# A change to a kernel

A Trainium2 kernel in raw Bass. Each change is traced through the code before it is run; then its result is given, and at the end why.

## The inputs

From the reference program:

~~~python
kernel_name = 'mk_decoder_postln_d1_seqx_r8_ff77a2'
~~~

The reference program's inputs, by name, type and shape:

~~~text
x: float32 [128, 64, 128]
ctx_1024: float32 [128, 64, 128]
L0_attn_W_in: float32 [384, 128]
L0_attn_W_out: float32 [128, 128]
L0_attn_ln_g: float32 [128]
L0_attn_ln_b: float32 [128]
L0_xattn_ln1_g: float32 [128]
L0_xattn_ln1_b: float32 [128]
L0_xattn_ln2_g: float32 [128]
L0_xattn_ln2_b: float32 [128]
L0_xattn_Wq: float32 [128, 1024]
L0_xattn_Wkv: float32 [128, 2048]
L0_xattn_Wo: float32 [1024, 128]
L0_ffn_W1: float32 [8, 128, 512]
L0_ffn_b1: float32 [8, 512]
L0_ffn_W2: float32 [8, 512, 128]
L0_ffn_b2: float32 [8, 128]
L0_ffn_Wg: float32 [128, 8]
L0_ffn_bg: float32 [8]
~~~

## The kernel

This version passes the check below. Parts that the changes do not touch are left out, as marked.

~~~python
import concourse.bass as bass
from concourse import mybir
from contextlib import ExitStack
FFN_ROWS = 256
def ffn_tiles(tokens, experts):
    return (2 * tokens + experts * (FFN_ROWS - 1)) // FFN_ROWS
def decoder_layer(nc, x, ctx_in, w_in, w_out, ln_g, ln_b, ln1_g, ln1_b, ln2_g, ln2_b,
                  w_q, w_kv, w_o, expert_w, w_g, b_g, rot_cos, rot_sin, batch_of, eye,
                  before, expert_ids, region_base, row_ids, tile_ids, x_rows, y_rows, out):
    F32 = mybir.dt.float32
    BF16 = mybir.dt.bfloat16
    I32 = mybir.dt.int32
# ... lines 13 to 16 left out
    B, S, D = x.shape
    P = 128
# ... lines 19 to 26 left out
    ROT = D // 2
# ... lines 28 to 49 left out
    FIRST_IN = HALF_TILES + RING + X_SLOTS - 1
    SUM_AT = [FIRST_IN - 5 + 3 * g for g in range(HALF_GROUPS)]
    QS_SCALE = 1.0 / HD ** 0.5
    x_t = x.rearrange("(t b) s d -> t (b s) d", b=BT)
    ctx_t = ctx_in.rearrange("(t b) s d -> t (b s) d", b=BT)
    out_z = out.rearrange("(t b) s d -> t (b s) d", b=BT)
    ctx = ExitStack()
    with ctx:
        def sb(name, shape, dt=F32):
            return ctx.enter_context(nc.sbuf_tensor(name, shape, dt))
        def pb(name):
            return ctx.enter_context(nc.psum_tensor(name, [P, 512], F32))
        def sem(name):
            return ctx.enter_context(nc.semaphore(name))
        ident = sb("ident", [P, P])
        cosb = sb("cosb", [P, ROT])
        sinb = sb("sinb", [P, ROT])
        member = sb("member", [P, BT])
        m_half = sb("m_half", [P, ZT])
        gcol = sb("gcol", [P, 1])
        bcol = sb("bcol", [P, 1])
        g_ctx = sb("g_ctx", [P, 1])
# ... lines 72 to 78 stand in the diff
        value_w = sb("value_w", [P, H, D])
        win_raw = sb("win_raw", [P, 3, D])
        wout_raw = sb("wout_raw", [P, D])
        wq_raw = sb("wq_raw", [P, H * HD])
        wkv_raw = sb("wkv_raw", [P, 2 * H * HD])
        wo_raw = sb("wo_raw", [P, H // 2, D])
        wqT = sb("wqT", [P, H // 2, D])
        wkT = sb("wkT", [P, H // 2, D])
        wvT = sb("wvT", [P, H // 2, D])
        X_RING = 4
        x_raw = sb("x_raw", [P, X_RING, D])
        c_raw = sb("c_raw", [P, X_RING, D])
        st_in = sb("st_in", [P, 2, 2, 6])
        mv_in = sb("mv_in", [P, 2, 2, 2])
        ve_in = sb("ve_in", [P, 2, 2])
# ... lines 94 to 100 stand in the diff
        se_qk = sb("se_qk", [P, 2, 2])
        rs_qk = sb("rs_qk", [P, 2, 2])
        turned = sb("turned", [P, 2, 2, ROT])
        kv_prod = sb("kv_prod", [P, 2, D])
        k_pick = sb("k_pick", [P, 2, BT])
        yT = sb("yT", [P, 2, P])
        z1 = sb("z1", [P, 2, D])
        st_z1 = sb("st_z1", [P, 2, 6])
        mv_z1 = sb("mv_z1", [P, 2, 2])
        ve_z1 = sb("ve_z1", [P, 2, 2])
        rs_z1 = sb("rs_z1", [P, 2, 2])
        l_hat = sb("l_hat", [P, 2, D])
        KV_RING = 4
        kv_hi = sb("kv_hi", [P, KV_RING, BT, D], F32R)
        kv_lo = sb("kv_lo", [P, KV_RING, BT, D], F32R)
        kvT = sb("kvT", [P, 4, 4, S])
        lT_hi = sb("lT_hi", [P, 2, 2, P], F32R)
        lT_lo = sb("lT_lo", [P, 2, 2, P], F32R)
        u_sb = sb("u_sb", [P, 2, 2 * BT, H, S])
        tT = sb("tT", [P, 2, H, P])
        z2 = sb("z2", [P, 2, D])
        st_z2 = sb("st_z2", [P, 2, 6])
# ... lines 123 to 215 left out
        def A_QKV(j):
            return chain_bank(j)[:, 0:3 * D]
        def A_XT(j):
            return chain_bank(j)[:, 384:512]
# ... lines 220 to 230 left out
        F_XT = ps_u[:, 0:T]
        F_H = [ps_s, [ps_pT, ps_a]]
        F_Y = [ps_t[:, 0:TB * D], ps_o[:, 0:TB * D]]
        def KVT(j):
            return (ps_pT if 2 <= j < 4 else ps_u)[:, 0:BT * P]
        def U_BANK(n):
            return ps_t if n < 8 and n % 2 else ps_u
        s_norm = sem("s_norm")
        s_rot = sem("s_rot")
        s_lat = sem("s_lat")
        s_gate = sem("s_gate")
        s_place = sem("s_place")
        s_ident = sem("s_ident")
        s_win = sem("s_win")
        s_wq = sem("s_wq")
        s_wk = sem("s_wk")
        s_wv = sem("s_wv")
        s_wo = sem("s_wo")
        half_set = sem("half_set")
        win_kept = sem("win_kept")
        prep_ps = sem("prep_ps")
        prep_act = sem("prep_act")
# ... lines 253 to 260 stand in the diff
        x2T_ps x2T_done gate_ps logits_done gexp_done top_done top_at_done den_i_done
# ... lines 262 to 269 stand in the diff
         x2_done, x2T_ps, x2T_done, gate_ps, logits_done, gexp_done,
         top_done, top_at_done, den_i_done, weight_done, atf_done, picked_done, mask_done, seen_done, rows_kept,
         rids_kept, rank_ps, pos_all_done, pos_sel_done, pos_f_done, pos_done, pad_ready, tab,
         tab_ready, f_xT_ps, f_x_upper_done, f_xT_done, f_w_upper_done, f_w1_hi_done, f_w1_lo_done, f_h_ps, f_h_done, f_y_ps, f_yb_done, f_id_done, f_y_done, e_sum_done, e_z_done, e_stats,
         e_moments, e_eps, e_rstd, e_nm_done, e_out_done) = [sem(n) for n in names]
        s_out = [sem(f"s_out{q}") for q in range(RING)]
        x_routed = [sem("x_routed0"), sem("x_routed1")]
        PAD_RING = 4
        pad_filled = [sem(f"pad_filled{q}") for q in range(PAD_RING)]
        dump_filled = sem("dump_filled")
        f_in = [sem(f"f_in{q}") for q in range(X_SLOTS)]
        fw_in = [sem(f"fw_in{q}") for q in range(W_RING)]
        y_routed = [sem(f"y_routed{q}") for q in range(RING)]
        e_in = [sem(f"e_in{q}") for q in range(RING)]
        def count(n):
            return max(n, 0) if isinstance(n, int) else n
        def settle(eng):
            eng.nop(nofuse=True)
        def periods(eng, period):
            for t in range(NT):
                period(t, t % 4)
        def on(t, lag):
            return not isinstance(t, int) or 0 <= t + lag < NT
# ... lines 293 to 298 left out
        banks = [ps_s[0], ps_s[1], ps_pT, ps_b, ps_t]
        BANKS = len(banks)
# ... lines 301 to 313 left out
        def job_bank(at):
            if at < EARLY:
                return banks[at % BANKS]
            return ps_t if at == EARLY + 1 else ps_o
        def prep_kept(at):
            if at in DVE_JOBS:
                return prep_dve, DVE_JOBS.index(at) + 1
            return prep_act, ACT_JOBS.index(at) + 1
        block = ctx.enter_context(nc.Block())
        @block.sync
        def _(sp):
            def load(j):
                q = j % X_RING
                sp.wait_ge(z1_done, count(j - (X_RING - 1)))
                sp.wait_ge(c_hat_done, count(j - (X_RING - 1)))
# ... lines 329 to 344 left out
            pad_rows = pad_row[:].rearrange("p (o d) -> p o d", o=1).to_broadcast([P, TB, ROW])
# ... lines 346 to 349 left out
            def clear(n):
                q = n % PAD_RING
                sp.wait_ge(pad_filled[q], 16 * (n // PAD_RING))
                sp.dma_start(regions[n * P:(n + 1) * P], pad_row[:].rearrange("p (o d) -> p o d", o=1).to_broadcast([P, E, ROW])
# ... lines 354 to 414 left out
        def _(pool):
# ... lines 416 to 426 left out
            pool.dma_start(bg_sb[:], b_g.rearrange("(o d) -> o d", o=1).to_broadcast([P, E])).then_inc(s_gate, 16)
            def rstd(var, ve, rs, eps, moments, n_moments, eps_done, rstd_done, j):
                pool.wait_ge(moments, n_moments)
                nc.gpsimd.tensor_tensor(ve, var, eps[:, 0:var.shape[-1]], ALU.add).then_inc(eps_done, 1)
                pool.wait_ge(eps_done, j + 1)
                nc.gpsimd.tensor_tensor(rs, ve, m_half[:, 0:rs.shape[-1]], ALU.pow).then_inc(rstd_done, 1)
            def scale(t, k):
# ... lines 434 to 436 left out
                nc.gpsimd.tensor_tensor(
                    probs_n[:, sl], probs[:, sl],
                    inv_sum[:, sl, :].rearrange("p (u o) -> p u o", o=1).to_broadcast([P, UP, P]),
                    ALU.mult).then_inc(p_done, 1)
            def route(j, q, sl):
                pool.wait_ge(rows_kept, j + 1)
                pool.wait_ge(rids_kept, j + 1)
                pool.wait_ge(weight_done, j + 1)
                pool.wait_ge(pos_done, j + 1)
                pool.wait_ge(pad_filled[j % PAD_RING], 16 * (j // PAD_RING + 1))
                settle(pool)
                pool.indirect_dma_start(
                    out=x_rows, out_offset=bass.IndirectOffsetOnAxis(ap=pos_i[:, q, sl:sl + 1].bitcast(U32), axis=0),
                    in_=routed[:, q, sl], in_offset=None, bounds_check=E * CAP - 1,
                    oob_is_err=False).then_inc(x_routed[q], 16)
            def in_rstds(j):
                q = j % 2
                rstd(mv_in[:, q, :, 1], ve_in[:, q], rs_in[:, q], eps_ln, in_moments, 2 * j + 2, in_eps, in_rstd, j)
            def z1_rstds(j):
                q = j % 2
                rstd(mv_z1[:, q, 1:2].to_broadcast([P, 2]), ve_z1[:, q], rs_z1[:, q], eps_x1, z1_moments, j + 1, z1_eps, z1_rstd, j)
            def qk_rstds(j):
                q = j % 2
                rstd(ss_qk[:, q], se_qk[:, q], rs_qk[:, q], eps_l2, sq_done, 2 * j + 2, qk_eps, qk_rstd, j)
# ... lines 461 to 466 stand in the diff
                pool.wait_ge(kvT_ps, count(j - 1))
                nc.gpsimd.tensor_scalar(c_hat[:, q], c_raw[:, j % X_RING], mv_in[:, q, 1, 0:1], rs_in[:, q, 1:2],
                                        ALU.subtract, ALU.mult).then_inc(c_hat_done, 1)
            def latent_hat(j):
                q = j % 2
                pool.wait_ge(z1_rstd, j + 1)
                nc.gpsimd.tensor_scalar(l_hat[:, q], z1[:, q], mv_z1[:, q, 0:1], rs_z1[:, q, 1:2],
                                        ALU.subtract, ALU.mult).then_inc(l_hat_done, 1)
            def period(t, c):
                p = c % 2
                for k in range(UNITS):
                    if k == 0 and on(t, -2):
                        z2_rstds(t - 2)
                    if on(t, 0):
                        scale(t, k)
                    if k == 0 and on(t, 5):
                        in_rstds(t + 5)
                    if k == 0 and on(t, 4):
                        z1_rstds(t + 4)
                    if k == 1 and on(t, 5):
# ... lines 487 to 492 stand in the diff
                        route(t - 4, p, 0)
                    if k == 1 and on(t, -5):
                        route(t - 5, 1 - p, 1)
            pool.wait_ge(half_set, 7)
            in_rstds(0)
# ... lines 498 to 505 stand in the diff
            z1_rstds(1)
# ... lines 507 to 513 stand in the diff
            latent_hat(2)
# ... lines 515 to 520 stand in the diff
            def result_out(i):
                q = i % RING
                pool.wait_ge(f_y_done, TB * (i + 1))
                pool.wait_ge(f_id_done, i + 1)
                for b in range(TB):
                    settle(pool)
                    pool.indirect_dma_start(
                        out=y_rows, out_offset=bass.IndirectOffsetOnAxis(ap=f_id[:, q, b:b + 1].bitcast(U32), axis=0),
                        in_=f_y[:, q, b], in_offset=None, bounds_check=2 * N - 1, oob_is_err=False).then_inc(y_routed[q], 16)
            def sum_rows(g, parts):
                q = g % RING
                pool.wait_ge(e_in[q], 16 * (g // RING + 1))
                pool.wait_ge(e_out_done, count(ZT * g - ZT * (RING - 1)))
                nc.gpsimd.tensor_tensor(e_z[q][:, 0:parts], e_y[:, q, 0, 0:parts], e_y[:, q, 1, 0:parts],
                                        ALU.add).then_inc(e_sum_done, 1)
            def out_rstds(g):
                q = g % RING
                rstd(e_mv[:, q, :, 1], e_ve[:, q], e_rs[:, q], eps_out, e_moments, ZT * (g + 1), e_eps, e_rstd, g)
            z2_rstds(NT - 2)
            route(NT - 5, (NT - 5) % 2, 1)
            for sl in range(2):
                route(NT - 4, NT % 2, sl)
            for i in range(NF):
# ... lines 544 to 550 left out
                    for j in range(NT - 2, NT):
                        for sl in range(2):
                            route(j, j % 2, sl)
                if i in SUM_AT:
                    sum_rows(SUM_AT.index(i), ZT)
                if i - 1 in SUM_AT:
                    out_rstds(SUM_AT.index(i - 1))
            for g in range(HALF_GROUPS, NZ):
                sum_rows(g, ZT // 2)
                if g > HALF_GROUPS:
                    out_rstds(g - 1)
            out_rstds(NZ - 1)
        @block.scalar
        def _(act):
            act.dma_start(win_raw[:], w_in.rearrange("(c p) d -> p c d", p=P)).then_inc(s_win, 16)
            act.dma_start(wout_raw[:], w_out).then_inc(s_win, 16)
            act.dma_start(gcol[:], ln_g.rearrange("(p o) -> p o", o=1)).then_inc(s_norm, 16)
            act.dma_start(bcol[:], ln_b.rearrange("(p o) -> p o", o=1)).then_inc(s_norm, 16)
            act.dma_start(cosb[:], rot_cos).then_inc(s_rot, 16)
            act.dma_start(sinb[:], rot_sin).then_inc(s_rot, 16)
            act.dma_start(member[:], batch_of).then_inc(s_rot, 16)
            def keep_prepared(at):
                kind, g, dst = jobs[at]
# ... lines 574 to 580 stand in the diff
                elif kind == "m":
                    nc.scalar.activation(heads_of(g, score_hi[:]), bank[:].rearrange("p (c d) -> p c d", c=4), ACT.Copy,
                                         scale=QS_SCALE).then_inc(prep_act, 1)
                else:
# ... lines 585 to 591 stand in the diff
                act.wait_ge(qkv_ps, j + 1)
                act.wait_ge(sq_done, 2 * j)
                nc.scalar.activation(qkv[:, q], A_QKV(j), ACT.Copy).then_inc(qkv_done, 1)
                for i in range(2):
                    nc.scalar.activation(sq_junk[:, i], A_QKV(j)[:, i * D:(i + 1) * D], ACT.Square,
                                         accum_out=ss_qk[:, q, i:i + 1]).then_inc(sq_done, 1)
            def keep_kvT(j):
                own = j % 4
                act.wait_ge(kvT_ps, j + 1)
                l_part, c_part = (KVT(j)[:, i * P:(i + 1) * P].rearrange("p (b s) -> p b s", b=BT) for i in range(2))
                nc.scalar.activation(kvT[:, own, 0:4:2], l_part, ACT.Identity, scale=g_lat[:, 0:1],
                                     bias=b_lat[:, 0:1]).then_inc(kvT_done, 1)
                nc.scalar.activation(lT_hi[:, own // 2, own % 2], KVT(j)[:, 0:P], ACT.Identity, scale=g_lat[:, 0:1],
                                     bias=b_lat[:, 0:1]).then_inc(kvT_done, 1)
                nc.scalar.activation(kvT[:, own, 1:4:2], c_part, ACT.Identity, scale=g_ctx[:, 0:1],
                                     bias=b_ctx[:, 0:1]).then_inc(kvT_done, 1)
            def keep_rows(j):
                act.wait_ge(kv_ps, j + 1)
                act.wait_ge(t_ps, count(4 * (j - 3)))
                nc.scalar.activation(kv_hi[:, j % KV_RING], KV_BACK.rearrange("p (b d) -> p b d", b=BT),
                                     ACT.Copy).then_inc(kv_hi_done, 1)
            def keep_u(n):
                h, pair = 2 * (n % 8), n // 8 % 2
                act.wait_ge(u_ps, n + 1)
                nc.scalar.activation(u_sb[:, pair, :, h:h + 2, :].rearrange("p n h s -> p h n s"),
                                     U_BANK(n)[:].rearrange("p (h n s) -> p h n s", h=2, s=S), ACT.Copy).then_inc(u_done, 1)
# ... lines 618 to 625 left out
            def round_pT(t, k):
# ... lines 627 to 629 left out
                nc.scalar.activation(pT_hi[:, ss], ps_pT[:], ACT.Copy).then_inc(pT_hi_done, 1)
            def keep_t(t, k, p):
# ... lines 632 to 636 left out
                nc.scalar.activation(tT[:, pp, hf * HH:(hf + 1) * HH, b * S:(b + 1) * S],
                                     ps_t[:].rearrange("p (h q) -> p h q", q=S), ACT.Copy).then_inc(t_done, 1)
# ... lines 639 to 643 left out
            def keep_x2T(j):
                act.wait_ge(x2T_ps, j + 1)
                nc.scalar.activation(x2T[:, j % 2], B_XT, ACT.Copy).then_inc(x2T_done, 1)
            def upper_weights(i):
                act.wait_ge(f_w_upper_done, i + 1)
                nc.scalar.activation(f_w1_hi[:, i % 2], f_w_upper[:, i % 2], ACT.Copy).then_inc(f_w1_hi_done, 1)
# ... lines 650 to 679 left out
            act.wait_ge(s_norm, 32)
# ... lines 681 to 723 left out
            def norm_out(g):
# ... lines 725 to 727 left out
                for c in range(ZT):
                    nc.scalar.activation(e_out[:, q, c], e_z[q][:, c], ACT.Identity, scale=e_rs[:, q, c:c + 1],
# ... lines 730 to 758 left out
        def _(dve):
# ... lines 760 to 766 left out
            def keep_prepared(at):
                kind, g, dst = jobs[at]
                bank = job_bank(at)
                if kind == "m":
                    dve.wait_ge(prep_act, ACT_JOBS.index(at) + 1)
                    nc.vector.scalar_tensor_tensor(heads_of(g, score_lo[:]), bank[:].rearrange("p (c d) -> p c d", c=4), QS_SCALE,
                                                   heads_of(g, score_hi[:]).bitcast(F32), ALU.mult, ALU.subtract).then_inc(prep_dve, 1)
                    return
                dve.wait_ge(prep_ps, at + 1)
                if kind == "t":
                    nc.vector.tensor_copy(dst, bank[:]).then_inc(prep_dve, 1)
                else:
                    nc.vector.tensor_copy(dst, bank[:].rearrange("p (c d) -> p c d", c=4)).then_inc(prep_dve, 1)
            def in_sums(j):
                dve.wait_ge(x_in[j % X_RING], 16 * (j // X_RING + 1))
                settle(dve)
                nc.vector.bn_stats(st_in[:, j % 2, 0], x_raw[:, j % X_RING]).then_inc(in_stats, 1)
                dve.wait_ge(c_in[j % X_RING], 16 * (j // X_RING + 1))
                settle(dve)
                nc.vector.bn_stats(st_in[:, j % 2, 1], c_raw[:, j % X_RING]).then_inc(in_stats, 1)
            def in_mean(j, i):
                dve.wait_ge(in_stats, 2 * j + i + 1)
                settle(dve)
                nc.vector.bn_aggr(mv_in[:, j % 2, i], st_in[:, j % 2, i]).then_inc(in_moments, 1)
            def in_hats(j):
# ... lines 792 to 797 stand in the diff
                pairs = qk(j).rearrange("p w (i two) -> p w i two", two=2)
                trn = turned[:, j % 2].rearrange("p w (i two) -> p w i two", two=2)
                sn = sinb[:].rearrange("p (o i two) -> p o i two", o=1, two=2)
# ... lines 801 to 819 stand in the diff
                dve.wait_ge(at_ps, j + 1)
                for b in range(BT):
                    nc.vector.tensor_scalar(yT[:, j % 2, b * S:(b + 1) * S], A_QT(j)[:, b * S:(b + 1) * S],
                                            A_AT(j)[:, b:b + 1], None, ALU.mult).then_inc(yT_done, 1)
            def z1_sum(j):
                dve.wait_ge(wo_ps, j + 1)
                dve.wait_ge(qk_rstd, j + 1)
                nc.vector.scalar_tensor_tensor(z1[:, j % 2], A_O(j), rs_qk[:, j % 2, 0:1], x_raw[:, j % X_RING], ALU.mult, ALU.add).then_inc(z1_done, 1)
            def z1_sums(j):
                dve.wait_ge(z1_done, j + 1)
                settle(dve)
                nc.vector.bn_stats(st_z1[:, j % 2], z1[:, j % 2]).then_inc(z1_stats, 1)
            def z1_mean(j):
                dve.wait_ge(z1_stats, j + 1)
                settle(dve)
                nc.vector.bn_aggr(mv_z1[:, j % 2], st_z1[:, j % 2]).then_inc(z1_moments, 1)
            def x1_norm(j):
                dve.wait_ge(z1_rstd, j + 1)
                nc.vector.tensor_scalar(rows[:, j % ROWS_RING], z1[:, j % 2], mv_z1[:, j % 2, 0:1], rs_z1[:, j % 2, 0:1],
                                        ALU.subtract, ALU.mult).then_inc(x1_done, 1)
            def rows_low(j):
                dve.wait_ge(kv_hi_done, j + 1)
                nc.vector.tensor_tensor(kv_lo[:, j % KV_RING], KV_BACK.rearrange("p (b d) -> p b d", b=BT),
                                        kv_hi[:, j % KV_RING].bitcast(F32), ALU.subtract).then_inc(kv_lo_done, 1)
            def split_latents(j):
# ... lines 845 to 847 left out
                nc.vector.tensor_tensor(lT_lo[:, pair, l].rearrange("p (b s) -> p b s", s=S), kvT[:, c3, 0:4:2],
                                        lT_hi[:, pair, l].bitcast(F32).rearrange("p (b s) -> p b s", s=S),
                                        ALU.subtract).then_inc(lT_done, 1)
# ... lines 851 to 855 left out
            def keep_counts(n):
                then(nc.vector.tensor_copy(cnt_f[:, n, 0], B_COUNT))
                then(nc.vector.tensor_scalar(cnt_f[:, n, 1], B_COUNT, float(T - 1), None, ALU.add))
# ... lines 859 to 862 left out
            def half_lists():
                then(nc.vector.tensor_copy(list_len[:, 0], nt_f[:, 0, 0]))
                then(nc.vector.tensor_tensor(list_len[:, 1], nt_f[:, 0, 1], nt_f[:, 0, 0], ALU.subtract))
                then(nc.vector.tensor_copy(list_at[:, 1:3], nt_f[:, 0]))
            def list_rows(n, lists):
# ... lines 868 to 870 left out
                then(nc.vector.tensor_tensor_scan(list_end[:, n, 0:m], ones_row[:, 0:m], length, 0.0, ALU.mult, ALU.add))
                then(nc.vector.tensor_tensor(list_off[:, n, 0:m], at, list_end[:, n, 0:m], ALU.subtract))
                then(nc.vector.tensor_tensor(list_off[:, n, 0:m], list_off[:, n, 0:m], length, ALU.add))
                then(nc.vector.scalar_tensor_tensor(list_row[:, n, 0:m].rearrange("p (l e) -> p l e", e=E),
                                                    list_off[:, n, 0:m].rearrange("p (l e) -> p l e", e=E), float(T),
                                                    rbase[:].rearrange("p (o e) -> p o e", o=1).to_broadcast([P, lists, E]),
                                                    ALU.mult, ALU.add))
            def tile_rows(n, m):
                then(nc.vector.tensor_tensor(row_step[:, n, 0:m], list_row[:, n, 1:m + 1], list_row[:, n, 0:m], ALU.subtract))
                then(nc.vector.tensor_scalar(past[0:NF, n, 0:m], list_end[0:NF, n, 0:m], tids[0:NF, 0:1], None, ALU.is_le))
                then(nc.vector.tensor_tensor(past_step[0:NF, n, 0:m], past[0:NF, n, 0:m], row_step[0:NF, n, 0:m], ALU.mult))
                then(nc.vector.tensor_reduce(row_sum[0:NF, n:n + 1], past_step[0:NF, n, 0:m], axis=AX.X, op=ALU.add))
                then(nc.vector.tensor_reduce(list_f[0:NF, n:n + 1], past[0:NF, n, 0:m], axis=AX.X, op=ALU.add))
            def tile_table(n):
                then(nc.vector.tensor_scalar(base_f[0:NF, n:n + 1], row_sum[0:NF, n:n + 1], tid_rows[0:NF, 0:1], float(E * CAP),
                                             ALU.add, ALU.min))
# ... lines 887 to 890 left out
            def rowsT(i):
# ... lines 892 to 899 left out
                nc.vector.tensor_tensor(f_xT_lo[:, i % 2], F_XT, f_x_upper[:, i % 2], ALU.subtract).then_inc(f_xT_done, 1)
            def split_weights(i):
# ... lines 902 to 908 left out
                nc.vector.tensor_tensor(f_w1_lo[:, i % 2], w[:, 0:F], f_w_upper[:, i % 2], ALU.subtract).then_inc(f_w1_lo_done, 1)
            def period(t, c, part=None):
# ... lines 911 to 922 left out
                def keep_pT(k):
                    m, ss = t * 4 + (k - 1), (k - 1) % 2
                    dve.wait_ge(pT_hi_done, m + 1)
                    nc.vector.tensor_tensor(pT_lo[:, ss], ps_pT[:], pT_hi[:, ss].bitcast(F32), ALU.subtract).then_inc(pT_lo_done, 1)
                def z2_sum():
                    dve.wait_ge(o_ps, t - 1)
                    dve.wait_ge(x1_done, t - 1)
                    nc.vector.tensor_tensor(z2[:, p], ps_o[:, 0:D], rows[:, (t - 2) % ROWS_RING], ALU.add).then_inc(z2_done, 1)
# ... lines 931 to 938 left out
                def x2_norm():
                    dve.wait_ge(z2_rstd, t - 1)
                    nc.vector.tensor_scalar(rows[:, (t - 2) % ROWS_RING], z2[:, p], mv_z2[:, p, 0:1], rs_z2[:, p, 0:1],
                                            ALU.subtract, ALU.mult).then_inc(x2_done, 1)
                def gate_logits():
                    dve.wait_ge(gate_ps, t - 2)
                    nc.vector.tensor_tensor(logits[:, p3], B_GATE, bg_sb[:], ALU.add).then_inc(logits_done, 1)
# ... lines 946 to 949 left out
                def gate_shift():
                    dve.wait_ge(top_done, t - 2)
                    nc.vector.tensor_scalar(neg_top[:, p3], top[:, p3, 0:1], -1.0, None, ALU.mult).then_inc(neg_top_done, 1)
# ... lines 953 to 962 left out
                def gate_picked():
                    dve.wait_ge(atf_done, t - 2)
                    nc.vector.tensor_tensor(picked[:, p3], eids[:].rearrange("p (o e) -> p o e", o=1).to_broadcast([P, 2, E]),
                                            top_atf[:, p3].rearrange("p (s o) -> p s o", o=1).to_broadcast([P, 2, E]),
                                            ALU.is_equal).then_inc(picked_done, 1)
                def gate_mask():
                    dve.wait_ge(picked_done, t - 2)
                    nc.vector.tensor_tensor(mask[:, p3], picked[:, p3, 0], picked[:, p3, 1], ALU.add).then_inc(mask_done, 1)
                def seen_add():
                    dve.wait_ge(mask_done, t - 3)
                    dve.wait_ge(rank_ps, t - 4)
                    nc.vector.tensor_tensor(seen[:, 1 - p], seen[:, p], mask[:, p], ALU.add).then_inc(seen_done, 1)
                def route_rows():
                    dve.wait_ge(x_routed[p], (t - (p + 4)) * 16)
                    dve.wait_ge(den_i_done, t - 3)
                    nc.vector.tensor_scalar(routed[:, p, :, D], gexp[:, p], den_i[:, p, 0:1], 2.0,
                                            ALU.mult, ALU.mult).then_inc(weight_done, 1)
                    dve.wait_ge(x2_done, t - 3)
                    settle(dve)
                    nc.vector.tensor_copy(routed[:, p, :, 0:D],
                                          rows[:, one((t - 4) % ROWS_RING), :].to_broadcast([P, 2, D])).then_inc(rows_kept, 1)
                    nc.vector.tensor_copy(routed[:, p, :, D + 1:D + 2].bitcast(I32).rearrange("p s o -> p o s"),
                                          rids[:, one(t - 4), :]).then_inc(rids_kept, 1)
                def place_all():
# ... lines 987 to 989 left out
                    nc.vector.tensor_tensor(pos_all[:, p], B_RANK, rbase[:], ALU.add).then_inc(pos_all_done, 1)
                def place_picked():
                    dve.wait_ge(pos_all_done, t - 3)
                    nc.vector.tensor_tensor(pos_sel[:, p], picked[:, p], pos_all[:, p:p + 1].to_broadcast([P, 2, E]),
                                            ALU.mult).then_inc(pos_sel_done, 1)
                def place_sum():
                    dve.wait_ge(pos_sel_done, t - 3)
                    nc.vector.tensor_reduce(pos_f[:, p], pos_sel[:, p], axis=AX.X, op=ALU.add).then_inc(pos_f_done, 1)
# ... lines 998 to 1007 left out
                if part == "turned":
# ... lines 1009 to 1056 left out
                if on(t, 4):
                    z1_mean(t + 4)
                if t < 2:
                    keep_prepared(EARLY + 5 if t else EARLY + 1)
                if on(t, 0):
                    row_max(1)
                if unit_on(t, -1):
                    keep_pT(0)
                if on(t, -3):
                    gate_logits()
                if on(t, -2):
                    x2_norm()
                if on(t, -3):
                    gate_top()
                if on(t, 5):
                    in_hats(t + 5)
                if on(t, -3):
                    gate_shift()
                if on(t, 0):
                    inverse_sum(1)
                if on(t, 4):
                    x1_norm(t + 4)
                if unit_on(t, 0):
# ... lines 1080 to 1085 stand in the diff
                    gate_top_at()
                if on(t, 0):
                    inverse_sum(2)
                if on(t, -4):
                    place_all()
                if t == 0:
                    keep_prepared(EARLY + 3)
                if unit_on(t, 1):
                    keep_pT(2)
                if on(t, 0):
                    row_max(3)
                if on(t, -3):
                    gate_inverse()
                if on(t, 5):
                    rot_turn(t + 5)
                if on(t, -3):
                    gate_ids()
                if on(t, 5):
                    rot_cos_part(t + 5)
                if on(t, -3):
                    gate_picked()
                if on(t, 5):
                    rot_add(t + 5)
# ... lines 1109 to 1133 left out
                    list_rows(0, 1)
                if t == HALF + 7:
                    tile_rows(0, E - 1)
                if t == HALF + 8:
                    tile_table(0)
            def stats(j):
                dve.wait_ge(c_hat_done, count(j - 1))
                in_sums(j)
                in_mean(j, 0)
                in_mean(j, 1)
            def rotate(j):
                rot_turn(j)
                rot_cos_part(j)
                rot_add(j)
            def pick(j):
                pick_keys(j)
                kv_product(j)
            def residual(j):
                z1_sum(j)
                z1_sums(j)
                z1_mean(j)
            stats(0)
# ... lines 1156 to 1161 stand in the diff
            rotate(0)
            keep_prepared(1)
            stats(2)
            pick(0)
            rotate(1)
            scale_queries(0)
            pick(1)
            residual(0)
            keep_prepared(3)
            scale_queries(1)
            x1_norm(0)
            residual(1)
            keep_prepared(5)
# ... lines 1175 to 1183 stand in the diff
            pick(2)
            keep_prepared(8)
            rotate(3)
            rows_low(0)
            scale_queries(2)
            pick(3)
            residual(2)
            stats(4)
            scale_queries(3)
# ... lines 1193 to 1198 stand in the diff
            nc.vector.tensor_copy(tri_bf[:], tri[:]).then_inc(pad_ready, 1)
            nc.vector.tensor_scalar(tid_rows[0:NF], tids[0:NF], float(T), None, ALU.mult).then_inc(pad_ready, 1)
            rotate(4)
            x1_norm(3)
            pick(4)
            split_latents(2)
            scale_queries(4)
            periods(dve, period)
            def result(i):
                q = i % RING
                dve.wait_ge(f_y_ps, i + 1)
                dve.wait_ge(f_y_done, count(TB * i - TB))
                nc.vector.tensor_tensor(f_yb[:, i % 2], F_Y[i % 2].rearrange("p (b d) -> p b d", d=D),
                                        f_w[i % W_RING][:, B2_AT:B2_AT + D].rearrange("p (o d) -> p o d", o=1).to_broadcast([P, TB, D]),
                                        ALU.add).then_inc(f_yb_done, 1)
                dve.wait_ge(y_routed[q], 16 * TB * (i // RING))
                nc.vector.tensor_copy(f_id[:, q], f_x[:, i % X_SLOTS, :, D + 1]).then_inc(f_id_done, 1)
                dve.wait_ge(f_yb_done, i + 1)
                for b in range(TB):
                    nc.vector.scalar_tensor_tensor(f_y[:, q, b], f_yb[:, i % 2, b], f_x[:, i % X_SLOTS, b, D:D + 1],
                                                   f_x[:, i % X_SLOTS, b, 0:D], ALU.mult, ALU.add).then_inc(f_y_done, 1)
            def ffn(i):
# ... lines 1221 to 1225 left out
            def sum_rest(g):
# ... lines 1227 to 1230 left out
                nc.vector.tensor_tensor(e_z[q][:, ZT // 2:ZT], e_y[:, q, 0, ZT // 2:ZT], e_y[:, q, 1, ZT // 2:ZT],
                                        ALU.add).then_inc(e_z_done, 1)
# ... lines 1233 to 1244 left out
            def out_shift(g):
                q = g % RING
                dve.wait_ge(e_rstd, g + 1)
                nc.vector.scalar_tensor_tensor(e_nm[:, q], e_mv[:, q, :, 0], -1.0, e_rs[:, q], ALU.mult, ALU.mult).then_inc(e_nm_done, 1)
            period(NT, 0, "z2")
            period(NT, 0, "gate")
            period(NT, 0, "turned")
# ... lines 1252 to 1285 left out
            then(nc.vector.tensor_tensor(list_len[:, 2], nt_f[:, 1, 1], nt_f[:, 0, 1], ALU.subtract))
# ... lines 1287 to 1305 left out
        def _(pe):
            pe.wait_ge(s_ident, 16)
            pe.wait_ge(s_win, 32)
            def prepare(at):
                kind, what, _ = jobs[at]
                bank = job_bank(at)
# ... lines 1312 to 1331 left out
                for c in range(4):
                    o = bank[:, c * P:(c + 1) * P]
# ... lines 1334 to 1384 left out
                nc.tensor.matmul(ps_t[:], kv_hi[:, own, b], pT_hi[:, ss], start=True, stop=False)
                nc.tensor.matmul(ps_t[:], kv_lo[:, own, b], pT_hi[:, ss], start=False, stop=False)
                pe.wait_ge(pT_lo_done, m + 1)
                nc.tensor.matmul(ps_t[:], kv_hi[:, own, b], pT_lo[:, ss], start=False, stop=True).then_inc(t_ps, 1)
            def latents_part(n):
                pair = n // 8 % 2
                if n % 4 == 0:
                    tiles = min(n // 4 + 2, NT) if n >= 8 else 2
                    pe.wait_ge(lT_done, tiles)
                    pe.wait_ge(kvT_done, 3 * tiles)
                pe.wait_ge(u_done, n if n >= 8 else count(n - 1))
                l_hi = lT_hi[:, pair].rearrange("p l s -> p (l s)")
                l_lo = lT_lo[:, pair].rearrange("p l s -> p (l s)")
                for j in range(2):
                    h = 2 * (n % 8) + j
                    u = U_BANK(n)[:, j * 2 * P:(j + 1) * 2 * P]
                    nc.tensor.matmul(u, score_hi[:, h], l_hi, start=True, stop=False)
                    nc.tensor.matmul(u, score_hi[:, h], l_lo, start=False, stop=False)
                    last = nc.tensor.matmul(u, score_lo[:, h], l_hi, start=False, stop=True)
                last.then_inc(u_ps, 1)
            def turn_x(j):
                pe.wait_ge(x_hat_done, j + 1)
# ... lines 1407 to 1414 stand in the diff
                nc.tensor.transpose(A_QT(j), qkv[:, j % 2, 0:D], ident[:])
                nc.tensor.matmul(A_AT(j), kv_prod[:, j % 2], k_pick[:, j % 2], start=True, stop=True).then_inc(at_ps, 1)
            def project(j):
                pe.wait_ge(yT_done, 2 * j + 2)
                nc.tensor.matmul(A_O(j), yT[:, j % 2], woutT[:], start=True, stop=True).then_inc(wo_ps, 1)
            def turn_latents(j):
                pe.wait_ge(l_hat_done, j + 1)
                pe.wait_ge(c_hat_done, j + 1)
                pe.wait_ge(kvT_done, 3 * j)
                nc.tensor.transpose(KVT(j)[:, 0:P], l_hat[:, j % 2], ident[:])
                last = nc.tensor.transpose(KVT(j)[:, P:2 * P], c_hat[:, j % 2], ident[:])
                last.then_inc(kvT_ps, 1)
            def turn_rows_back(j):
                pe.wait_ge(kv_lo_done, min(j, 2))
                for b in range(BT):
                    last = nc.tensor.transpose(KV_BACK[:, b * D:(b + 1) * D],
                                               kvT[:, j % 4, 2 * b:2 * b + 2].rearrange("p n s -> p (n s)"), ident[:])
                last.then_inc(kv_ps, 1)
            def gate(t):
                pe.wait_ge(x2T_done, t - 2)
                nc.tensor.matmul(B_GATE, x2T[:, (t - 3) % 2], wg_sb[:], start=True, stop=True).then_inc(gate_ps, 1)
            def rank(t):
# ... lines 1437 to 1488 left out
                        make_qkv(t + 5)
                    if k and unit_on(t, k - 2):
                        weigh(t, k, p)
                    if k == 1 and on(t, 5):
                        turn_x(t + 5)
                    if k == 1 and on(t, 2):
                        pe.wait_ge(logits_done, count(t - 2))
                        turn_rows_back(t + 2)
                    if k == 3 and on(t, 4):
                        pe.wait_ge(u_done, 4 * t + 12)
                        turn_latents(t + 4)
                    if k == 3 and on(t, 5):
                        turn_queries(t + 5)
                    if t == 0 and k == 0:
                        prepare(EARLY)
                        prepare(EARLY + 1)
                    if t == 0 and k:
                        prepare(EARLY + 1 + k)
                    if t == 1 and k == 0:
                        prepare(EARLY + 5)
                    if t == NT - 2 and k == 3:
                        rowsT(0)
# ... lines 1511 to 1517 stand in the diff
            turn_queries(0)
            prepare(2)
            turn_queries(1)
            pe.wait_ge(prep_act, 1)
            project(0)
            prepare(3)
            project(1)
            prepare(4)
            prepare(5)
            turn_latents(0)
            prepare(6)
            turn_latents(1)
            turn_x(2)
            prepare(7)
            make_qkv(2)
            turn_x(3)
            prepare(8)
            make_qkv(3)
            for kept in range(5, EARLY):
                pe.wait_ge(*prep_kept(kept))
            latents_part(0)
            turn_rows_back(0)
# ... lines 1540 to 1683 left out
~~~

## The check

Each version is built for the chip and then run in the instruction-level simulator with its race detector on. The run must end, and the outputs must be finite and agree with the reference within bounds. A version can fail by a data race, a semaphore race, a deadlock, NaN or inf, wrong values, a read of memory that it has not written, or a refusal by the build. The simulator fills memory that was never written with NaN and refuses most reads of bytes that still belong to an earlier tile.

## Change 1, to the kernel above

~~~diff
--- before.py
+++ after.py
@@ -72,7 +72,8 @@
         b_ctx = sb("b_ctx", [P, 1])
         g_lat = sb("g_lat", [P, 1])
         b_lat = sb("b_lat", [P, 1])
-        winT = sb("winT", [P, 3 * D])
+        winT_hi = sb("winT_hi", [P, 3 * D], F32R)
+        winT_lo = sb("winT_lo", [P, 3 * D], F32R)
         woutT = sb("woutT", [P, D])
         score_hi = sb("score_hi", [P, H, D], F32R)
         score_lo = sb("score_lo", [P, H, D], F32R)
@@ -94,7 +95,9 @@
         rs_in = sb("rs_in", [P, 2, 2])
         x_hat = sb("x_hat", [P, 2, D])
         c_hat = sb("c_hat", [P, 2, D])
-        xnT = sb("xnT", [P, 2, D])
+        xn_full = sb("xn_full", [P, 2, D])
+        xnT_hi = sb("xnT_hi", [P, 2, D], F32R)
+        xnT_lo = sb("xnT_lo", [P, 2, D], F32R)
         qkv = sb("qkv", [P, 2, 3 * D])
         sq_junk = sb("sq_junk", [P, 2, D])
         ss_qk = sb("ss_qk", [P, 2, 2])
@@ -253,8 +256,8 @@
         prep_dve = sem("prep_dve")
         x_in = [sem(f"x_in{q}") for q in range(X_RING)]
         c_in = [sem(f"c_in{q}") for q in range(X_RING)]
-        names = """in_stats in_moments in_eps in_rstd x_hat_done c_hat_done xT_ps xnT_done qkv_ps qkv_done sq_done
-        qk_eps qk_rstd rot_turned rot_cosed rot_done kvp_done pick_done at_ps yT_done wo_ps
+        names = """in_stats in_moments in_eps in_rstd x_hat_done c_hat_done xT_ps xnT_done xn_full_done xnT_lo_done qkv_ps qkv_done sq_done
+        qk_eps qk_rstd rot_step kvp_done pick_done at_ps yT_done wo_ps
         neg_top_done g_lat_set kv_ps z1_done z1_stats z1_moments z1_eps z1_rstd x1_done l_hat_done
         kv_hi_done kv_lo_done kvT_ps kvT_done lT_done u_ps u_done s_ps max_done exp_done inv_done p_done pT_ps pT_hi_done pT_lo_done
         t_ps t_done o_ps z2_done z2_stats z2_moments z2_eps z2_rstd x2_done
@@ -262,8 +265,8 @@
         weight_done atf_done picked_done mask_done seen_done rows_kept rids_kept rank_ps pos_all_done pos_sel_done pos_f_done
         pos_done pad_ready tab tab_ready f_xT_ps f_x_upper_done f_xT_done f_w_upper_done f_w1_hi_done f_w1_lo_done f_h_ps f_h_done f_y_ps f_yb_done f_id_done f_y_done
         e_sum_done e_z_done e_stats e_moments e_eps e_rstd e_nm_done e_out_done""".split()
-        (in_stats, in_moments, in_eps, in_rstd, x_hat_done, c_hat_done, xT_ps, xnT_done, qkv_ps, qkv_done, sq_done,
-         qk_eps, qk_rstd, rot_turned, rot_cosed, rot_done, kvp_done, pick_done, at_ps, yT_done, wo_ps,
+        (in_stats, in_moments, in_eps, in_rstd, x_hat_done, c_hat_done, xT_ps, xnT_done, xn_full_done, xnT_lo_done, qkv_ps, qkv_done, sq_done,
+         qk_eps, qk_rstd, rot_step, kvp_done, pick_done, at_ps, yT_done, wo_ps,
          neg_top_done, g_lat_set, kv_ps, z1_done, z1_stats, z1_moments, z1_eps, z1_rstd, x1_done, l_hat_done,
          kv_hi_done, kv_lo_done, kvT_ps, kvT_done, lT_done, u_ps, u_done, s_ps, max_done, exp_done, inv_done,
          p_done, pT_ps, pT_hi_done, pT_lo_done, t_ps, t_done, o_ps, z2_done, z2_stats, z2_moments, z2_eps, z2_rstd,
@@ -461,6 +464,11 @@
             def z2_rstds(j):
                 q = j % 2
                 rstd(mv_z2[:, q, 1:2], ve_z2[:, q], rs_z2[:, q], eps_ln, z2_moments, j + 1, z2_eps, z2_rstd, j)
+            def x_low(j):
+                q = j % 2
+                pool.wait_ge(xn_full_done, j + 1)
+                pool.wait_ge(xnT_done, j + 1)
+                nc.gpsimd.tensor_tensor(xnT_lo[:, q], xn_full[:, q], xnT_hi[:, q].bitcast(F32), ALU.subtract).then_inc(xnT_lo_done, 1)
             def ctx_hat(j):
                 q = j % 2
                 pool.wait_ge(in_rstd, j + 1)
@@ -487,6 +495,8 @@
                         ctx_hat(t + 5)
                     if k == 1 and on(t, 4):
                         latent_hat(t + 4)
+                    if k == 1 and on(t, 5):
+                        x_low(t + 5)
                     if k == 2 and on(t, 5):
                         qk_rstds(t + 5)
                     if k == 3 and on(t, -4):
@@ -498,8 +508,10 @@
             in_rstds(1)
             ctx_hat(0)
             ctx_hat(1)
+            x_low(0)
             qk_rstds(0)
             in_rstds(2)
+            x_low(1)
             qk_rstds(1)
             z1_rstds(0)
             latent_hat(0)
@@ -507,7 +519,9 @@
             latent_hat(1)
             in_rstds(3)
             ctx_hat(2)
+            x_low(2)
             qk_rstds(2)
+            x_low(3)
             ctx_hat(3)
             qk_rstds(3)
             z1_rstds(2)
@@ -515,6 +529,7 @@
             in_rstds(4)
             z1_rstds(3)
             latent_hat(3)
+            x_low(4)
             ctx_hat(4)
             qk_rstds(4)
             periods(pool, period)
@@ -574,7 +589,7 @@
                 bank = job_bank(at)
                 act.wait_ge(prep_ps, at + 1)
                 if kind == "in":
-                    nc.scalar.activation(winT[:], bank[:, 0:3 * D], ACT.Copy).then_inc(win_kept, 1)
+                    nc.scalar.activation(winT_hi[:], bank[:, 0:3 * D], ACT.Copy).then_inc(win_kept, 1)
                     nc.scalar.activation(woutT[:], bank[:, 3 * D:4 * D], ACT.Copy, scale=0.5).then_inc(prep_act, 1)
                 elif kind == "t":
                     nc.scalar.activation(dst, bank[:], ACT.Copy).then_inc(prep_act, 1)
@@ -585,7 +600,7 @@
                     nc.scalar.activation(dst, bank[:].rearrange("p (c d) -> p c d", c=4), ACT.Copy).then_inc(prep_act, 1)
             def x_turned(j):
                 act.wait_ge(xT_ps, j + 1)
-                nc.scalar.activation(xnT[:, j % 2], A_XT(j), ACT.Identity, scale=gcol[:, 0:1],
+                nc.scalar.activation(xnT_hi[:, j % 2], A_XT(j), ACT.Identity, scale=gcol[:, 0:1],
                                      bias=bcol[:, 0:1]).then_inc(xnT_done, 1)
             def keep_qkv(j):
                 q = j % 2
@@ -792,6 +807,10 @@
                 dve.wait_ge(in_rstd, j + 1)
                 nc.vector.tensor_scalar(x_hat[:, j % 2], x_raw[:, j % X_RING], mv_in[:, j % 2, 0, 0:1], rs_in[:, j % 2, 0:1],
                                         ALU.subtract, ALU.mult).then_inc(x_hat_done, 1)
+            def x_full(j):
+                dve.wait_ge(xnT_done, j + 1)
+                nc.vector.tensor_scalar(xn_full[:, j % 2], A_XT(j), gcol[:, 0:1], bcol[:, 0:1],
+                                        ALU.mult, ALU.add).then_inc(xn_full_done, 1)
             def qk(j):
                 return qkv[:, j % 2, 0:2 * D].rearrange("p (w d) -> p w d", w=2)[:, :, 0:ROT]
             def rot_turn(j):
@@ -801,19 +820,19 @@
                 dve.wait_ge(qkv_done, j + 1)
                 for i in range(2):
                     nc.vector.tensor_tensor(trn[:, :, :, i], pairs[:, :, :, 1 - i],
-                                            sn[:, :, :, i].to_broadcast([P, 2, ROT // 2]), ALU.mult).then_inc(rot_turned, 1)
+                                            sn[:, :, :, i].to_broadcast([P, 2, ROT // 2]), ALU.mult).then_inc(rot_step, 1)
             def rot_cos_part(j):
-                dve.wait_ge(rot_turned, 2 * j + 2)
+                dve.wait_ge(rot_step, 4 * j + 2)
                 nc.vector.tensor_tensor(qk(j), qk(j), cosb[:].rearrange("p (o d) -> p o d", o=1).to_broadcast([P, 2, ROT]),
-                                        ALU.mult).then_inc(rot_cosed, 1)
+                                        ALU.mult).then_inc(rot_step, 1)
             def rot_add(j):
-                dve.wait_ge(rot_cosed, j + 1)
-                nc.vector.tensor_tensor(qk(j), qk(j), turned[:, j % 2], ALU.add).then_inc(rot_done, 1)
+                dve.wait_ge(rot_step, 4 * j + 3)
+                nc.vector.tensor_tensor(qk(j), qk(j), turned[:, j % 2], ALU.add).then_inc(rot_step, 1)
             def pick_keys(j):
                 dve.wait_ge(qk_rstd, j + 1)
                 nc.vector.tensor_scalar(k_pick[:, j % 2], member[:], rs_qk[:, j % 2, 1:2], None, ALU.mult).then_inc(pick_done, 1)
             def kv_product(j):
-                dve.wait_ge(rot_done, j + 1)
+                dve.wait_ge(rot_step, 4 * j + 4)
                 nc.vector.tensor_tensor(kv_prod[:, j % 2], qkv[:, j % 2, D:2 * D], qkv[:, j % 2, 2 * D:3 * D],
                                         ALU.mult).then_inc(kvp_done, 1)
             def scale_queries(j):
@@ -1080,6 +1099,8 @@
                     keep_pT(1)
                 if on(t, 0):
                     row_max(2)
+                if on(t, 5):
+                    x_full(t + 5)
                 if on(t, 2):
                     rows_low(t + 2)
                 if on(t, -3):
@@ -1156,6 +1177,11 @@
             stats(1)
             in_hats(0)
             in_hats(1)
+            dve.wait_ge(s_norm, 32)
+            x_full(0)
+            dve.wait_ge(prep_act, 1)
+            nc.vector.tensor_tensor(winT_lo[:], banks[0][:, 0:3 * D], winT_hi[:].bitcast(F32), ALU.subtract).then_inc(win_kept, 1)
+            x_full(1)
             dve.wait_ge(s_lat, 64)
             nc.vector.tensor_scalar(g_lat[:], g_lat[:], (1 + EPS_LN) ** -0.5, None, ALU.mult).then_inc(g_lat_set, 1)
             dve.wait_ge(s_rot, 48)
@@ -1175,9 +1201,11 @@
             stats(3)
             in_hats(2)
             x1_norm(1)
+            x_full(2)
             keep_prepared(6)
             split_latents(0)
             in_hats(3)
+            x_full(3)
             rotate(2)
             keep_prepared(7)
             split_latents(1)
@@ -1193,6 +1221,7 @@
             rows_low(1)
             x1_norm(2)
             in_hats(4)
+            x_full(4)
             residual(3)
             dve.wait_ge(s_gate, 32)
             dve.wait_ge(s_place, 64)
@@ -1407,8 +1436,11 @@
                 pe.wait_ge(z1_done, count(j if j >= FILL else j - 1))
                 nc.tensor.transpose(A_XT(j), x_hat[:, j % 2], ident[:]).then_inc(xT_ps, 1)
             def make_qkv(j):
-                pe.wait_ge(xnT_done, j + 1)
-                nc.tensor.matmul(A_QKV(j), xnT[:, j % 2], winT[:], start=True, stop=True).then_inc(qkv_ps, 1)
+                pe.wait_ge(xn_full_done, j + 1)
+                nc.tensor.matmul(A_QKV(j), xnT_hi[:, j % 2], winT_hi[:], start=True, stop=False)
+                nc.tensor.matmul(A_QKV(j), xnT_hi[:, j % 2], winT_lo[:], start=False, stop=False)
+                pe.wait_ge(xnT_lo_done, j + 1)
+                nc.tensor.matmul(A_QKV(j), xnT_lo[:, j % 2], winT_hi[:], start=False, stop=True).then_inc(qkv_ps, 1)
             def turn_queries(j):
                 pe.wait_ge(kvp_done, j + 1)
                 pe.wait_ge(pick_done, j + 1)
@@ -1511,7 +1543,7 @@
             prepare(0)
             turn_x(0)
             turn_x(1)
-            pe.wait_ge(win_kept, 1)
+            pe.wait_ge(win_kept, 2)
             make_qkv(0)
             make_qkv(1)
             prepare(1)
~~~

### Trace

1. The hunks, in order.
- `winT` becomes `winT_hi` and `winT_lo`, both F32R [P, 384].
- `xnT` becomes `xn_full` (F32), `xnT_hi` and `xnT_lo` (F32R), each with two slots.
- Semaphores `xn_full_done` and `xnT_lo_done` are added. `rot_turned`, `rot_cosed` and `rot_done` merge into `rot_step`.
- Pool gains `x_low(j)`, called in the period at k == 1 and in the prologue for j = 0 to 4.
- ACT writes `winT_hi` and `xnT_hi` in place of the old buffers.
- DVE gains `x_full(j)`, which reads PSUM `A_XT(j)`. The rotation waits are renumbered.
- The DVE period and prologue call `x_full`, and one prologue instruction writes `winT_lo` from `banks[0]`.
- PE `make_qkv` becomes three matmuls, and the wait on `win_kept` goes from 1 to 2.

2. Names and counts. Both name lists get `xn_full_done, xnT_lo_done` after `xnT_done`, and `rot_step` takes the place of three names in each, so the unpacking stays aligned. Whether an omitted line still uses an old name cannot be seen.

3. Does `rot_step` count correctly? Each tile adds 4, all on DVE: two in `rot_turn`, one in `rot_cos_part`, one in `rot_add`. For j = 0 the waits are 2, 3 and 4. For j = 3 they are 14, 15 and 16. Rotations run in order of j, and the visible `kv_product` waits for 4j + 4. A single in-order producer makes each threshold mean what the three old ones meant.

4. Operands. `x_full` on DVE has one PSUM tensor input and two [P, 1] SBUF pointers of the same dtype. `x_low` on Pool touches only SBUF. The subtraction for `winT_lo` has one PSUM and one SBUF tensor. The three matmuls pair F32R with F32R, as `score_hi` and `lT_hi` already do. These are legal. The added SBUF is about 3.5 KiB per partition, and the full total cannot be formed from the printed lines.

5. Is the accumulation group in `A_QKV(j)` safe beside `A_XT(j)` in the same bank? PE begins after `xn_full_done >= j + 1`. DVE increments that only after `xnT_done >= j + 1`, so the ACT read and the DVE read of the bank both end before the first matmul. The first matmul has start=True and nothing else opens a group there before the third. The wait on `xnT_lo_done` sits between the second and third, and holding a group open is harmless in itself.

6. Who writes `winT_lo` before its first read? DVE waits `prep_act >= 1`. ACT does `winT_hi` and then `woutT`, and the latter increments `prep_act`, so in-order ACT has finished `winT_hi`. DVE then makes `win_kept` 2, and PE waits for 2 before `make_qkv(0)`. `prepare(5)`, the next user of `banks[0]`, comes later on PE than that wait. The bank is not overwritten early.

7. Slot reuse: can `x_full(2)` overwrite `xn_full` slot 0 while Pool reads it? `x_full(2)` needs `xnT_done` 3, hence `turn_x(2)`, hence `z1_done >= 1` at least. `z1_sum(0)` needs `wo_ps` 1, which PE issues after `make_qkv(0)`, and that waited for `xnT_lo_done` 1. `x_low(0)` is therefore over. The same chain covers `xnT_hi` and `xnT_lo`.

8. New cross-engine waits make a ring possible, so the prologues need to be laid beside one another.
- PE: `prepare(0)`, `turn_x(0)`, `turn_x(1)`, wait `win_kept` 2, `make_qkv(0)`, `make_qkv(1)`, `prepare(1)`, `turn_queries(0)`.
- DVE: `stats(0)`, `stats(1)`, `in_hats(0)`, `in_hats(1)`, `x_full(0)`, `winT_lo`, `x_full(1)`, the `g_lat` scaling, wait `s_rot`, `rotate(0)`, `keep_prepared(1)`, `stats(2)`.
- Pool: `in_rstds(0)`, `in_rstds(1)`, `ctx_hat(0)`, `ctx_hat(1)`, `x_low(0)`, `qk_rstds(0)`, `in_rstds(2)`, `x_low(1)`, `qk_rstds(1)`.

9. First trip, j = 0. `x_full(0)` needs `xnT_done` 1. ACT's prologue order is left out, but x_turned(0) needs only `turn_x(0)` and `s_norm`. DVE then raises `xn_full_done` to 1, and Pool's `x_low(0)` raises `xnT_lo_done` to 1. `make_qkv(0)` completes, ACT keeps qkv, `sq_done` reaches 2 and `qk_rstds(0)` passes. `rotate(0)` passes on `qkv_done` 1. Tile 0 flows.

10. Second trip, j = 1. PE issues the first two matmuls of `make_qkv(1)` and stops at `pe.wait_ge(xnT_lo_done, j + 1)`, threshold 2. Its only producer is `x_low(1)` on Pool. Pool has just passed `qk_rstds(0)` and has `in_rstds(2)` in front of `x_low(1)`. `in_rstds(2)` calls `rstd(..., in_moments, 2 * j + 2, ...)`, so `pool.wait_ge(moments, n_moments)` asks for `in_moments >= 6`.

11. Who gives `in_moments` 5 and 6? `stats(0)` and `stats(1)` give 4. The next two come from `in_mean(2, 0)` and `in_mean(2, 1)` in `stats(2)`. On DVE, `stats(2)` stands behind `keep_prepared(1)`. For kinds other than "m" that runs `dve.wait_ge(prep_ps, at + 1)`, threshold 2. For kind "m" it waits for ACT's part of job 1, which itself waits `prep_ps` 2. Either path needs `prepare(1)`.

12. Where is `prepare(1)`? On PE, directly after `make_qkv(1)`. The body of `prepare` is partly left out, but the consumers count one `prep_ps` per job, so job 0 gives 1 and the second belongs to `prepare(1)`. The ring closes:
- PE at `xnT_lo_done` 2 waits for Pool's `x_low(1)`.
- Pool at `in_moments` 6 waits for DVE's `stats(2)`.
- DVE at `prep_ps` 2 waits for PE's `prepare(1)`, behind `make_qkv(1)`.
Can ACT break it? It produces none of these three semaphores. Before the change `make_qkv(1)` needed only `xnT_done` from ACT, so the Pool order was harmless.

13. Remaining places, briefly. The prologue has `in_rstds(3)` and `ctx_hat(2)` before `x_low(2)`. That is another cross-engine dependence, but it is never reached.

14. Weighing. The three waits form a closed cycle through in-order queues and do not depend on timing. No earlier race or bad read was found at tile 0. The forecast is a hang at the second `make_qkv`, with PE, Pool and DVE each waiting on the next. The left-out ACT prologue is the main thing not seen, and it cannot supply any missing increment.

Verdict before the run: it deadlocks (chance of passing: 3 in 100).

### Result

The version deadlocked.

~~~text
DeadlockException: Deadlock detected!
simulate(): machine quiescent with 18 timeline(s) still parked — deadlock:
  Core 0: DVE waits for PE, PE waits for PL, PL waits for DVE.
  Core 0: DVE is stuck at I-12626 (TensorCopy, kernel.py:792): prep_ps (Sem113) is 1 and must be >= 2. PE I-22229 (Matmult, kernel.py:1364) would add 1, but comes 4 instructions after I-22224, where PE is stuck; 13 more instructions would add to it.
  Core 0: PE is stuck at I-22224 (Matmult, kernel.py:1443): xnT_lo_done (Sem133) is 1 and must be >= 2. PL I-2808 (TensorTensor, kernel.py:471) would add 1
~~~

## Trying a fix

Steps 10 to 12 found this: PE is parked at `xnT_lo_done` 1 of 2, DVE at `prep_ps` 1 of 2, and Pool waits for DVE. The new `x_low(1)` call stands behind `in_rstds(2)`; a repair must put it before that wait for `stats(2)`.

~~~diff
--- before.py
+++ after.py
@@ -511,6 +511,6 @@
             x_low(0)
             qk_rstds(0)
+            x_low(1)
             in_rstds(2)
-            x_low(1)
             qk_rstds(1)
             z1_rstds(0)
~~~

`x_low(1)` needs only `x_full(1)` and `xnT_done` 2, both ahead of `rotate(0)`, so `make_qkv(1)` ends and `prepare(1)` frees DVE for `stats(2)`. Counts and space are unchanged. Tiles 2 and 3 trace through. The risk is tile 4: `x_full(4)` stands before `residual(3)` and `x_low(4)` after `z1_rstds(3)`, while PE's order there and `FILL` are left out. A pass is the likelier outcome. Chance of passing: 82 in 100.

The patched version passed the check.

The run confirms that `x_low(1)` ahead of `in_rstds(2)` opens the ring, and that tile 4's order, left open in the forecast, holds in the simulator; the patched version was not run on a chip. The try's "Tiles 2 and 3 trace through" also rests on ACT's prologue and the value of `FILL`, which are left out; the run, not the printed code, settles it. It cures the fault and keeps the whole change; `in_rstds(2)` can no longer run before `x_low(1)`. The cause's "a repair must put it before" is too strong: `stats(2)` ahead of `keep_prepared(1)` on DVE would open the same ring.

## Why change 1 failed

The rule is from the code: on an in-order queue, a wait must not sit ahead of the work that feeds it, directly or through other queues. Before the change `make_qkv(1)` waited only for `xnT_done`, so PE reached `prepare(1)` without anything that stands behind `in_rstds(2)` on Pool. The Trainium skill, in "Debugging Trainium Hangs", lists unsatisfiable semaphore waits as a cause of hangs, so a chip would hang too (not run).

The trace in hindsight. The trace's forecast was right, and steps 10 to 12 decided it. The 3.5 KiB of step 4 recounts as 1536 + 2048 = 3584 bytes. Steps 9 and 14 leaned on ACT's left-out prologue. In step 9, "Tile 0 flows" holds only through `rotate(0)`: `pick(0)` stands behind `keep_prepared(1)` and `stats(2)` on DVE and is never reached. Step 11 left the kind of job 1 open; the `TensorCopy` in the message shows that it is not "m". Step 12 took the left-out body of `prepare` to give one `prep_ps` per job, and the message agrees. The order in step 13, `in_rstds(3)` and `ctx_hat(2)` before `x_low(2)`, also stands in the patched version, which passed, so it does not deadlock there.

To carry over. When a change makes one engine wait for a new step on another, lay the queues side by side and follow every wait ahead of that step back to its producer, to see whether it depends on work behind the new wait.
